# Last row tile carried in two column halves from the gate sums to the store, the attended sum regrouped into three passes, and neighbouring split steps reordered

A Trainium2 kernel in raw Bass, reviewed for correctness before it was run.

## The reference

~~~python
import numpy as np
import jax
import jax.numpy as jnp
def _softmax(x, axis=-1):
    return jax.nn.softmax(x, axis=axis)
def _gelu(x):
    return jax.nn.gelu(x, approximate=True)
def _silu(x):
    return jax.nn.silu(x)
def _sigmoid(x):
    return jax.nn.sigmoid(x)
def _layernorm(x, axis=-1, eps=1e-05):
    m = jnp.mean(x, axis=axis, keepdims=True)
    v = jnp.var(x, axis=axis, keepdims=True)
    return (x - m) / jnp.sqrt(v + eps)
def _scatter_add(tgt, idx, src, axis=0):
    return tgt.at[idx].add(src)
def _segment_sum(src, seg, n):
    return jax.ops.segment_sum(src, seg, n)
kernel_name = 'mk_xattn_seq_d1_seqx_r4_473709'
def setup_inputs(seed: int=0):
    np.random.seed(seed)
    _w = jnp.asarray
    def _rec_inputs():
        import jax
        import jax.numpy as jnp
        _rk = jax.random.key(seed)
        x = -0.000125 + 0.9999 * jax.random.normal(jax.random.fold_in(_rk, 1), (2, 512, 512), jnp.float32)
        _lenS = 512 - jax.random.randint(jax.random.fold_in(_rk, 7), (2,), 0, max(1, 512 // 4) + 1, jnp.int32)
        _lenS2 = 1024 - jax.random.randint(jax.random.fold_in(_rk, 8), (2,), 0, max(1, 1024 // 4) + 1, jnp.int32)
        _ctx_1024P = jax.random.normal(jax.random.fold_in(_rk, 11), (2, 16, 256), jnp.float32)
        _ctx_1024c = jax.random.dirichlet(jax.random.fold_in(_rk, 511), 0.3 * jnp.ones((16,), jnp.float32), (2, 1024))
        _ctx_1024t = jnp.einsum('bsk,bkd->bsd', _ctx_1024c, _ctx_1024P)
        _ctx_1024t = _ctx_1024t * jax.lax.rsqrt(jnp.mean(jnp.square(_ctx_1024t)) + 1e-12) * 0.953939
        ctx_1024 = 4.13588e-05 + 0.999923 * (_ctx_1024t + 0.3 * jax.random.normal(jax.random.fold_in(_rk, 611), (2, 1024, 256), jnp.float32))
        return (x, ctx_1024)
    x, ctx_1024 = _rec_inputs()
    def _L0_xattn_setup():
        import jax, jax.numpy as jnp
        import numpy as np
        EPS = 1e-06
        def _rmsnorm(x, w):
            var = jnp.mean(jnp.square(x), axis=-1, keepdims=True)
            return x * jax.lax.rsqrt(var + EPS) * w
        key = jax.random.key(seed)
        ks = jax.random.split(key, 6)
        B, N, M = (4, 1024, 512)
        d_model, memory_dim = (512, 256)
        hidden_states = jax.random.normal(ks[0], (B, N, d_model), dtype=jnp.float32)
        memory = jax.random.normal(ks[1], (B, M, memory_dim), dtype=jnp.float32)
        W_mem = jax.random.normal(ks[2], (d_model, memory_dim), dtype=jnp.float32) / np.sqrt(memory_dim)
        W_gate = jax.random.normal(ks[3], (d_model, 2 * d_model), dtype=jnp.float32) / np.sqrt(2 * d_model)
        b_gate = jax.random.normal(ks[4], (d_model,), dtype=jnp.float32) * 0.01
        norm_w = jnp.ones((d_model,), dtype=jnp.float32)
        return {'hidden_states': hidden_states, 'memory': memory, 'W_mem': W_mem, 'W_gate': W_gate, 'b_gate': b_gate, 'norm_w': norm_w}
    _L0_xattn_all = _L0_xattn_setup()
    _L0_xattn_in = {k: v for k, v in _L0_xattn_all.items() if k in ('W_mem', 'W_gate', 'b_gate', 'norm_w')}
    del _L0_xattn_all
    return {'x': x, 'ctx_1024': ctx_1024, 'L0_xattn_W_mem': _L0_xattn_in['W_mem'], 'L0_xattn_W_gate': _L0_xattn_in['W_gate'], 'L0_xattn_b_gate': _L0_xattn_in['b_gate'], 'L0_xattn_norm_w': _L0_xattn_in['norm_w']}
def reference(x, ctx_1024, L0_xattn_W_mem, L0_xattn_W_gate, L0_xattn_b_gate, L0_xattn_norm_w):
    import jax
    import jax.numpy as jnp
    def _L0_xattn_ref(hidden_states, memory, W_mem, W_gate, b_gate, norm_w):
        import jax, jax.numpy as jnp
        import numpy as np
        EPS = 1e-06
        def _rmsnorm(x, w):
            var = jnp.mean(jnp.square(x), axis=-1, keepdims=True)
            return x * jax.lax.rsqrt(var + EPS) * w
        D = hidden_states.shape[-1]
        memory_proj = jnp.einsum('bme,de->bmd', memory, W_mem)
        scores = jnp.einsum('bnd,bmd->bnm', hidden_states, memory_proj) / jnp.sqrt(jnp.float32(D))
        attn = jax.nn.softmax(scores, axis=-1)
        memory_context = jnp.einsum('bnm,bmd->bnd', attn, memory_proj)
        gate_input = jnp.concatenate([hidden_states, memory_context], axis=-1)
        gate = jax.nn.sigmoid(jnp.einsum('bnf,df->bnd', gate_input, W_gate) + b_gate)
        fused = hidden_states + gate * memory_context
        return _rmsnorm(fused, norm_w)
    x = _L0_xattn_ref(x, ctx_1024, L0_xattn_W_mem, L0_xattn_W_gate, L0_xattn_b_gate, L0_xattn_norm_w)
    return x
_drawn_inputs = setup_inputs
def setup_inputs(seed=0):
    import zlib
    import numpy as np
    out = dict(_drawn_inputs(seed))
    spreads = {'L0_xattn_norm_w': (1.0, 0.2)}
    factors = {'L0_xattn_b_gate': 53.777}
    for name, (base, spread) in spreads.items():
        noise = np.random.default_rng([zlib.crc32(name.encode()), seed]).standard_normal(out[name].shape)
        drawn = base * np.exp(spread * noise) if base else spread * noise
        out[name] = jnp.asarray(drawn.astype(out[name].dtype))
    for name, factor in factors.items():
        out[name] = (out[name] * factor).astype(out[name].dtype)
    return out
~~~

## The kernel before

This version passed the check below.

~~~python
import concourse.bass as bass
from concourse import mybir
from contextlib import ExitStack
def xattn_kernel(nc, xT, ctxT, ctxN, w_mem, w_memT, w_gateT, x_rows, b_gate, norm_w, out):
    f32 = mybir.dt.float32
    f32r = mybir.dt.float32r
    ALU = mybir.AluOpType
    ACT = mybir.ActivationFunctionType
    AXIS = mybir.AxisListType
    P = 128
    B, _, KD, N = xT.shape
    KE, M = ctxT.shape[2:]
    KM = M // P
    D, E = KD * P, KE * P
    T = N // P
    BANK = 512
    SCALE = float(D) ** -0.5
    EPS = 1e-6
    RING = 10
    WARM = 35
    PAIRS = 3
    PROBS = 3
    assert N == BANK and D == BANK and M == 2 * BANK and KE == 2 and T == 4
    ctx = ExitStack()
    with ctx:
        def sb(name, shape, dt=f32):
            return ctx.enter_context(nc.sbuf_tensor(name, shape, dt))
        def pair(name, shape):
            return sb(name + "_hi", shape, f32r), sb(name + "_lo", shape, f32r)
        def sem(name):
            return ctx.enter_context(nc.semaphore(name))
        xT_s = pair("xT", [P, B, KD, N])
        ctxT_s = pair("ctxT", [P, KE, M])
        ctxN_s = pair("ctxN", [P, KM, E])
        wm_s = pair("wm", [P, KE, KD, P])
        wmT_s = pair("wmT", [P, KE, D])
        wgT_s = pair("wgT", [P, 2 * KD, D])
        qT_s = pair("qT", [P, KE, N])
        pT_s = pair("pT", [P, KM, N])
        aT_s = [w[:, KD:KD + KE] for w in wgT_s]
        wcT_s = [w[:].rearrange("p c k n -> p c (k n)") for w in wm_s]
        ring = sb("ring", [P, RING, BANK])
        QUAD = 32
        NQ = P // QUAD
        squares_of = [ring[:, 2 * n:2 * n + 2].rearrange("p a n -> p (a n)") for n in range(2)]
        placed = [ring[:, 2 * n:2 * n + 2].rearrange("p a n -> p (a n)") for n in range(2, 4)]
        passage = [nc.dram_tensor(f"passage{t}", [P, M], f32).ap() for t in range(T)]
        probs = sb("probs", [P, PROBS, M])
        ident = sb("ident", [P, P])
        warm = sb("warm", [P, P], mybir.dt.bfloat16)
        one = sb("one", [P, 1])
        table = sb("table", [P, 1])
        bias = sb("bias", [P, D])
        gain = sb("gain", [P, D])
        xr = sb("xr", [P, 2, D])
        gate = sb("gate", [P, 2, 1 + D])
        squares = sb("squares", [P, 1 + D])
        res = sb("res", [P, 2, D])
        neg_max = sb("neg_max", [P, B * T])
        row_sum = sb("row_sum", [P, B * T])
        inv_sum = sb("inv_sum", [P, B * T])
        mean_sq = sb("mean_sq", [P, B * T])
        left_sq = sb("left_sq", [P, 1])
        rstd = sb("rstd", [P, B * T])
        neg_half = sb("neg_half", [P, 1])
        wide = ctx.enter_context(nc.psum_tensor("wide", [P, PAIRS, 2, BANK], f32))
        acc = ctx.enter_context(nc.psum_tensor("acc", [P, 2, BANK], f32))
        blocks = []
        index_of = {}
        def block(key, src, operand, *place):
            hi, lo = (o[(slice(None), *place)] for o in operand)
            index_of[key] = len(blocks)
            blocks.append((src, hi, lo, key))
        def wm_block(c, half):
            ks = slice(half * KD // 2, (half + 1) * KD // 2)
            block(("wm", c, half), w_mem[:, c, ks], wm_s, c, ks)
        def xT_block(b, k):
            block(("xT", b, k), xT[b, :, k], xT_s, b, k)
        def ctxT_block(b, c, h):
            cols = slice(h * BANK, (h + 1) * BANK)
            block(("ctxT", b, c, h), ctxT[b, :, c, cols], ctxT_s, c, cols)
        def ctxN_block(b, j):
            rows = slice(2 * j, 2 * j + 2)
            block(("ctxN", b, j), ctxN[b, :, rows], ctxN_s, rows)
        def wgT_block(k):
            block(("wgT", k), w_gateT[:, k], wgT_s, k)
        wm_block(0, 0)
        xT_block(0, 0)
        wm_block(1, 0)
        xT_block(0, 1)
        wm_block(0, 1)
        xT_block(0, 2)
        wm_block(1, 1)
        xT_block(0, 3)
        for c in range(KE):
            for h in range(2):
                ctxT_block(0, c, h)
        for k in range(KD):
            xT_block(1, k)
        for k in range(KD, 2 * KD):
            wgT_block(k)
        for j in range(KM // 2):
            ctxN_block(0, j)
        for h in range(2):
            for c in range(KE):
                ctxT_block(1, c, h)
        for k in range(KD):
            wgT_block(k)
        for c in range(KE):
            block(("wmT", c), w_memT[:, c], wmT_s, c)
        for j in range(KM // 2):
            ctxN_block(1, j)
        NB = len(blocks)
        LAST = B * T - 1
        PARTS = (slice(0, D - P), slice(D - P, D))
        SIDES = (slice(0, D // 2), slice(D // 2, D))
        def slot(i):
            hi = blocks[i][1]
            if len(hi.shape) == 2:
                return ring[:, i % RING, 0:hi.shape[1]]
            a, c = hi.shape[1:]
            return ring[:, i % RING, 0:a * c].rearrange("p (a c) -> p a c", a=a)
        FIRST_ON_POOL = 28
        BY_ACT = (index_of["xT", 0, 0], index_of["xT", 0, 1])
        dve_lo = list(range(FIRST_ON_POOL))
        pool_lo = list(range(FIRST_ON_POOL, NB))
        loaded = [sem(f"loaded{i}") for i in range(NB)]
        vec_loaded = sem("vec_loaded")
        x_loaded = [sem(f"x_loaded{i}") for i in range(2)]
        stored = [sem(f"stored{i}") for i in range(2)]
        warm_set, one_set, neg_half_set = sem("warm_set"), sem("one_set"), sem("neg_half_set")
        eps_set = sem("eps_set")
        ones_set, ident_set = sem("ones_set"), sem("ident_set")
        act_ready = sem("act_ready")
        hi_act, lo_dve, lo_pool = sem("hi_act"), sem("lo_dve"), sem("lo_pool")
        q_sum, scores_sum, wc_sum, a_sum = sem("q_sum"), sem("scores_sum"), sem("wc_sum"), sem("a_sum")
        ga_sum, mc_sum, mc_part = sem("ga_sum"), sem("mc_sum"), sem("mc_part")
        turned, squared_up = sem("turned"), sem("squared_up")
        sent = [sem(f"sent{n}") for n in range(2)]
        landed = [sem(f"landed{n}") for n in range(2)]
        q_hi, q_lo = sem("q_hi"), sem("q_lo")
        maxed, exped, summed = sem("maxed"), sem("exped"), sem("summed")
        inv_done, normed = sem("inv_done"), sem("normed")
        pT_hi, pT_lo = sem("pT_hi"), sem("pT_lo")
        wc_hi, wc_lo = sem("wc_hi"), sem("wc_lo")
        a_hi, a_lo = sem("a_hi"), sem("a_lo")
        arg_done, tanh_done = sem("arg_done"), sem("tanh_done")
        gated, fused = sem("gated"), sem("fused")
        gated_part, fused_part = sem("gated_part"), sem("fused_part")
        squared, left_squared = sem("squared"), sem("left_squared")
        rstd_done, res_done = sem("rstd_done"), sem("res_done")
        last_gained, last_left, last_right = sem("last_gained"), sem("last_left"), sem("last_right")
        stored_left, stored_right = sem("stored_left"), sem("stored_right")
        def nth_tile(b, t):
            return T * b + t + 1
        def nth_chunk(b, c):
            return KE * b + c + 1
        uses = [("scores", 0), ("scores", 1), ("scores", 2), ("turn", 0), ("scores", 3), ("turn", 1),
                ("turn", 2), ("wc", 0), ("turn", 3)]
        uses += [("scores", 4), ("scores", 5), ("gate", 0), ("scores", 6), ("gate", 1), ("scores", 7)]
        uses += [("gate", j) for j in range(2, B * T)]
        def banks(kind, j):
            return uses.index((kind, j)) % PAIRS
        def wait_banks(eng, kind, j):
            n = uses.index((kind, j)) - PAIRS
            if n < 0:
                return
            kind, i = uses[n]
            if kind == "scores":
                eng.wait_ge(exped, i + 1)
            elif kind == "turn":
                eng.wait_ge(pT_lo, i + 1)
            elif kind == "wc":
                eng.wait_ge(wc_lo, KE)
            else:
                eng.wait_ge(gated, i + 1)
        def wait_hi(eng, i):
            eng.wait_ge(hi_act, i + 1)
        def wait_lo(eng, i):
            if i < FIRST_ON_POOL:
                eng.wait_ge(lo_dve, dve_lo.index(i) + 1)
            else:
                eng.wait_ge(lo_pool, pool_lo.index(i) + 1)
        def wait_place(eng, key):
            if key[0:2] == ("ctxT", 1):
                eng.wait_ge(scores_sum, T)
            if key[0:2] == ("ctxN", 1):
                eng.wait_ge(a_sum, nth_chunk(0, KE - 1))
        def by_quarter(operand, t):
            rows = operand[:, :, t * P:(t + 1) * P]
            return rows.rearrange("p k (q n) -> p q k n", q=NQ)
        def from_quarters(t):
            return placed[t % 2].rearrange("p (q k n) -> p q k n", q=NQ, k=KM)
        block_ctx = ctx.enter_context(nc.Block())
        @block_ctx.sync
        def _(sp):
            def load_x(j):
                sp.dma_start(xr[:, j % 2], x_rows[j]).then_inc(x_loaded[j % 2], 16)
            for i, (src, _, _, key) in enumerate(blocks):
                if i in BY_ACT:
                    continue
                if i >= RING:
                    wait_hi(sp, i - RING)
                    wait_lo(sp, i - RING)
                sp.dma_start(slot(i), src).then_inc(loaded[i], 16)
                if key == ("ctxT", 1, KE - 1, 1):
                    sp.dma_start(bias[:], b_gate.partition_broadcast(P)).then_inc(vec_loaded, 16)
                    sp.dma_start(gain[:], norm_w.partition_broadcast(P)).then_inc(vec_loaded, 16)
                    load_x(0)
                    load_x(1)
            def next_x(j):
                sp.wait_ge(fused, j - 1)
                load_x(j)
            def store(j):
                sp.wait_ge(res_done, j + 1)
                sp.dma_start(out[j], res[:, j % 2]).then_inc(stored[j % 2], 16)
            def send(t):
                sp.wait_ge(squared_up, t + 1)
                sp.dma_start(passage[t], squares_of[t % 2]).then_inc(sent[t % 2], 16)
            def fetch(t):
                if t < 2:
                    wait_lo(sp, NB - 1)
                else:
                    sp.wait_ge(pT_lo, T + t - 1)
                sp.wait_ge(sent[t % 2], 16 * (t // 2 + 1))
                quarters = passage[t].rearrange("(q j) (r f) -> r j q f", q=NQ, r=NQ)
                for r in range(NQ):
                    sp.dma_start(placed[t % 2][r * QUAD:(r + 1) * QUAD].rearrange("j (q f) -> j q f", q=NQ),
                                 quarters[r]).then_inc(landed[t % 2], 16)
            send(0)
            fetch(0)
            send(1)
            fetch(1)
            next_x(2)
            store(0)
            send(2)
            fetch(2)
            next_x(3)
            store(1)
            send(3)
            fetch(3)
            next_x(4)
            store(2)
            for j in range(3, LAST):
                if j + 2 < B * T:
                    next_x(j + 2)
                store(j)
            sp.wait_ge(last_left, 1)
            sp.dma_start(out[LAST, :, SIDES[0]], res[:, LAST % 2, SIDES[0]]).then_inc(stored_left, 16)
            for j, done in enumerate(stored):
                sp.wait_ge(done, 16 * (B * T // 2 - j))
            sp.wait_ge(stored_left, 16)
            sp.wait_ge(stored_right, 16)
        @block_ctx.gpsimd
        def _(pool):
            nc.gpsimd.memset(neg_half[:], -0.5).then_inc(neg_half_set, 1)
            nc.gpsimd.memset(ident[:], 1.0).then_inc(ones_set, 1)
            pool.wait_ge(ones_set, 1)
            nc.gpsimd.affine_select(ident[:], ident[:], [[-1, P]], ALU.is_equal, 0.0, base=0,
                                    channel_multiplier=1).then_inc(ident_set, 1)
            def split_lo(i):
                _, hi, lo, key = blocks[i]
                wait_hi(pool, i)
                wait_place(pool, key)
                nc.gpsimd.tensor_tensor(lo, slot(i), hi.bitcast(f32), ALU.subtract).then_inc(lo_pool, 1)
            def norm_factor(j):
                pool.wait_ge(squared, j + 1)
                col = slice(j, j + 1)
                nc.gpsimd.tensor_tensor(rstd[:, col], mean_sq[:, col], neg_half[:], ALU.pow)\
                    .then_inc(rstd_done, 1)
            for i in pool_lo:
                split_lo(i)
            pool.wait_ge(neg_half_set, 1)
            for j in range(B * T):
                norm_factor(j)
        @block_ctx.scalar
        def _(act):
            for i in BY_ACT:
                nc.scalar.dma_start(slot(i), blocks[i][0]).then_inc(loaded[i], 16)
            act.wait_ge(one_set, 1)
            nc.scalar.activation(table[:], one[:], ACT.Exp).then_inc(act_ready, 1)
            def split_hi(*ids):
                for i in ids:
                    _, hi, _, key = blocks[i]
                    act.wait_ge(loaded[i], 16)
                    wait_place(act, key)
                    nc.scalar.activation(hi, slot(i), ACT.Copy).then_inc(hi_act, 1)
            def query_hi(b, c):
                act.wait_ge(q_sum, nth_chunk(b, c))
                if b:
                    act.wait_ge(scores_sum, T)
                nc.scalar.activation(qT_s[0][:, c], acc[:, c], ACT.Copy, scale=SCALE).then_inc(q_hi, 1)
            def exponentials(j):
                act.wait_ge(maxed, j + 1)
                if j - PROBS >= T:
                    act.wait_ge(squared_up, j - PROBS - T + 1)
                elif j >= PROBS:
                    act.wait_ge(turned, j - PROBS + 1)
                nc.scalar.activation(probs[:, j % PROBS].rearrange("p (h m) -> p h m", h=2),
                                     wide[:, banks("scores", j)], ACT.Exp, bias=neg_max[:, j:j + 1],
                                     accum_out=row_sum[:, j:j + 1]).then_inc(exped, 1)
            def placed_hi(t):
                act.wait_ge(landed[t % 2], 16 * NQ * (t // 2 + 1))
                if t == 0:
                    act.wait_ge(a_sum, nth_chunk(0, KE - 1))
                nc.scalar.activation(by_quarter(pT_s[0], t), from_quarters(t), ACT.Copy).then_inc(pT_hi, 1)
            def turned_hi(j):
                act.wait_ge(turned, j + 1)
                rows = slice(j % T * P, (j % T + 1) * P)
                nc.scalar.activation(pT_s[0][:, :, rows],
                                     wide[:, banks("turn", j)].rearrange("p h (k n) -> p (h k) n", n=P),
                                     ACT.Copy).then_inc(pT_hi, 1)
            def weight_hi(c):
                act.wait_ge(wc_sum, c + 1)
                nc.scalar.activation(wcT_s[0][:, c], wide[:, banks("wc", 0), c], ACT.Copy).then_inc(wc_hi, 1)
            def attended_hi(b, c):
                act.wait_ge(a_sum, nth_chunk(b, c))
                if b:
                    act.wait_ge(mc_sum, nth_tile(b - 1, T - 1))
                nc.scalar.activation(aT_s[0][:, c], acc[:, c], ACT.Copy).then_inc(a_hi, 1)
            def gate_tanh(j):
                act.wait_ge(arg_done, j + 1)
                nc.scalar.activation(gate[:, j % 2, 1:], gate[:, j % 2, 1:], ACT.Tanh, scale=0.5)\
                    .then_inc(tanh_done, 1)
            def mean_square(j):
                act.wait_ge(fused, j + 1)
                if j == 0:
                    act.wait_ge(eps_set, 1)
                nc.scalar.activation(squares[:], gate[:, j % 2], ACT.Square, scale=SCALE,
                                     accum_out=mean_sq[:, j:j + 1]).then_inc(squared, 1)
            split_hi(0, 1, 2, 3, 4, 5, 6, 7, 8)
            query_hi(0, 0)
            split_hi(9, 10)
            query_hi(0, 1)
            split_hi(11, 12, 13)
            exponentials(0)
            split_hi(14, 15)
            exponentials(1)
            split_hi(16)
            exponentials(2)
            turned_hi(0)
            split_hi(17, 18)
            turned_hi(1)
            exponentials(3)
            query_hi(1, 0)
            split_hi(19)
            query_hi(1, 1)
            turned_hi(2)
            split_hi(20, 21)
            weight_hi(0)
            turned_hi(3)
            split_hi(22, 23)
            weight_hi(1)
            split_hi(*range(24, 34))
            attended_hi(0, 0)
            attended_hi(0, 1)
            split_hi(*range(34, NB))
            exponentials(4)
            exponentials(5)
            gate_tanh(0)
            placed_hi(0)
            mean_square(0)
            exponentials(6)
            gate_tanh(1)
            placed_hi(1)
            mean_square(1)
            exponentials(7)
            gate_tanh(2)
            mean_square(2)
            placed_hi(2)
            gate_tanh(3)
            placed_hi(3)
            mean_square(3)
            for c in range(KE):
                attended_hi(1, c)
            for j in range(T, LAST):
                gate_tanh(j)
                if j == LAST - 1:
                    gate_tanh(LAST)
                mean_square(j)
            act.wait_ge(squared, LAST)
            act.wait_ge(fused_part, 1)
            left = slice(0, 1 + PARTS[0].stop)
            nc.scalar.activation(squares[:, left], gate[:, LAST % 2, left], ACT.Square,
                                 scale=SCALE, accum_out=left_sq[:]).then_inc(left_squared, 1)
            right = res[:, LAST % 2, SIDES[1]]
            act.wait_ge(last_gained, 2)
            act.wait_ge(rstd_done, LAST + 1)
            nc.scalar.activation(right, right, ACT.Copy, scale=rstd[:, LAST:]).then_inc(last_right, 1)
            act.wait_ge(last_right, 1)
            nc.scalar.dma_start(out[LAST, :, SIDES[1]], right).then_inc(stored_right, 16)
        @block_ctx.vector
        def _(dve):
            nc.vector.memset(warm[:].bitcast(mybir.dt.uint32), 0).then_inc(warm_set, 1)
            nc.vector.memset(one[:], 1.0).then_inc(one_set, 1)
            nc.vector.memset(gate[:, :, 0:1], (EPS * D) ** 0.5).then_inc(eps_set, 1)
            def split_lo(*ids):
                for i in ids:
                    _, hi, lo, key = blocks[i]
                    wait_hi(dve, i)
                    wait_place(dve, key)
                    nc.vector.tensor_tensor(lo, slot(i), hi.bitcast(f32), ALU.subtract).then_inc(lo_dve, 1)
            def query_lo(b, c):
                dve.wait_ge(q_hi, nth_chunk(b, c))
                nc.vector.scalar_tensor_tensor(out=qT_s[1][:, c], in0=acc[:, c], scalar=SCALE,
                                               in1=qT_s[0][:, c].bitcast(f32), op0=ALU.mult,
                                               op1=ALU.subtract).then_inc(q_lo, 1)
            def row_max(j):
                dve.wait_ge(scores_sum, j + 1)
                nc.vector.reduce_max(neg_max[:, j:j + 1], wide[:, banks("scores", j)], AXIS.XY,
                                     negate=True).then_inc(maxed, 1)
            def normalize(j):
                dve.wait_ge(exped, j + 1)
                nc.vector.reciprocal(inv_sum[:, j:j + 1], row_sum[:, j:j + 1]).then_inc(inv_done, 1)
                dve.wait_ge(inv_done, j + 1)
                nc.vector.tensor_scalar(probs[:, j % PROBS], probs[:, j % PROBS], inv_sum[:, j:j + 1], None,
                                        ALU.mult).then_inc(normed, 1)
            def square_up(t):
                dve.wait_ge(normed, T + t + 1)
                if t < 2:
                    wait_lo(dve, NB - 7 + 2 * t)
                    wait_hi(dve, NB - 7 + 2 * t)
                else:
                    dve.wait_ge(sent[t % 2], 16 * (t // 2))
                nc.vector.transpose(squares_of[t % 2].rearrange("p (r k n) -> p k r n", r=NQ, k=KM),
                                    probs[:, (T + t) % PROBS].rearrange("p (k r n) -> p k r n", r=NQ, k=KM))\
                    .then_inc(squared_up, 1)
            def placed_lo(t):
                dve.wait_ge(pT_hi, T + t + 1)
                nc.vector.tensor_tensor(by_quarter(pT_s[1], t), from_quarters(t),
                                        by_quarter(pT_s[0], t).bitcast(f32), ALU.subtract).then_inc(pT_lo, 1)
            def turned_lo(j):
                dve.wait_ge(pT_hi, j + 1)
                rows = slice(j % T * P, (j % T + 1) * P)
                nc.vector.tensor_tensor(pT_s[1][:, :, rows],
                                        wide[:, banks("turn", j)].rearrange("p h (k n) -> p (h k) n", n=P),
                                        pT_s[0][:, :, rows].bitcast(f32), ALU.subtract).then_inc(pT_lo, 1)
            def weight_lo(c):
                dve.wait_ge(wc_hi, c + 1)
                nc.vector.tensor_tensor(wcT_s[1][:, c], wide[:, banks("wc", 0), c],
                                        wcT_s[0][:, c].bitcast(f32), ALU.subtract).then_inc(wc_lo, 1)
            def attended_lo(b, c):
                dve.wait_ge(a_hi, nth_chunk(b, c))
                nc.vector.tensor_tensor(aT_s[1][:, c], acc[:, c], aT_s[0][:, c].bitcast(f32),
                                        ALU.subtract).then_inc(a_lo, 1)
            def gate_arg(j):
                if j == 0:
                    dve.wait_ge(vec_loaded, 32)
                dve.wait_ge(ga_sum, j + 1)
                if j >= 2:
                    dve.wait_ge(squared, j - 1)
                    dve.wait_ge(res_done, j - 1)
                nc.vector.tensor_tensor(gate[:, j % 2, 1:], wide[:, banks("gate", j), 0], bias[:], ALU.add)\
                    .then_inc(arg_done, 1)
            def gated_context(j):
                dve.wait_ge(tanh_done, j + 1)
                dve.wait_ge(mc_sum, j + 1)
                nc.vector.scalar_tensor_tensor(out=gate[:, j % 2, 1:], in0=gate[:, j % 2, 1:], scalar=1.0,
                                               in1=wide[:, banks("gate", j), 1], op0=ALU.add,
                                               op1=ALU.mult).then_inc(gated, 1)
            def fuse(j):
                dve.wait_ge(gated, j + 1)
                dve.wait_ge(x_loaded[j % 2], 16 * (j // 2 + 1))
                nc.vector.scalar_tensor_tensor(out=gate[:, j % 2, 1:], in0=gate[:, j % 2, 1:],
                                               scalar=0.5, in1=xr[:, j % 2],
                                               op0=ALU.mult, op1=ALU.add).then_inc(fused, 1)
            def finish(j):
                dve.wait_ge(rstd_done, j + 1)
                if j >= 2:
                    dve.wait_ge(stored[j % 2], 16 * (j // 2))
                nc.vector.scalar_tensor_tensor(out=res[:, j % 2], in0=gate[:, j % 2, 1:],
                                               scalar=rstd[:, j:j + 1], in1=gain[:],
                                               op0=ALU.mult, op1=ALU.mult).then_inc(res_done, 1)
            def finish_last():
                n = LAST % 2
                row = gate[:, n, 1:]
                dve.wait_ge(x_loaded[n], 16 * (LAST // 2 + 1))
                dve.wait_ge(tanh_done, LAST + 1)
                for i, cols in enumerate(PARTS):
                    dve.wait_ge(mc_part, i + 1)
                    nc.vector.scalar_tensor_tensor(out=row[:, cols], in0=row[:, cols], scalar=1.0,
                                                   in1=acc[:, i, cols], op0=ALU.add,
                                                   op1=ALU.mult).then_inc(gated_part, 1)
                    dve.wait_ge(gated_part, i + 1)
                    nc.vector.scalar_tensor_tensor(out=row[:, cols], in0=row[:, cols], scalar=0.5,
                                                   in1=xr[:, n, cols], op0=ALU.mult,
                                                   op1=ALU.add).then_inc(fused_part, 1)
                finish(LAST - 1)
                dve.wait_ge(fused_part, 2)
                dve.wait_ge(left_squared, 1)
                nc.vector.tensor_tensor_reduce(squares[:, 1 + PARTS[1].start:], row[:, PARTS[1]],
                                               row[:, PARTS[1]], 1.0 / D, left_sq[:], ALU.mult, ALU.add,
                                               mean_sq[:, LAST:]).then_inc(squared, 1)
                dve.wait_ge(stored[n], 16 * (LAST // 2))
                for cols in SIDES:
                    nc.vector.tensor_tensor(res[:, n, cols], row[:, cols], gain[:, cols], ALU.mult)\
                        .then_inc(last_gained, 1)
                dve.wait_ge(last_gained, 1)
                dve.wait_ge(rstd_done, LAST + 1)
                nc.vector.tensor_scalar(res[:, n, SIDES[0]], res[:, n, SIDES[0]], rstd[:, LAST:], None,
                                        ALU.mult).then_inc(last_left, 1)
            split_lo(0, 1, 2, 3, 4, 5, 6, 7, 8)
            query_lo(0, 0)
            split_lo(9, 10)
            query_lo(0, 1)
            split_lo(11, 12)
            row_max(0)
            split_lo(13)
            row_max(1)
            normalize(0)
            split_lo(14)
            row_max(2)
            normalize(1)
            split_lo(15)
            normalize(2)
            split_lo(16)
            turned_lo(0)
            split_lo(17)
            row_max(3)
            turned_lo(1)
            split_lo(18)
            normalize(3)
            query_lo(1, 0)
            split_lo(19)
            query_lo(1, 1)
            turned_lo(2)
            split_lo(20)
            weight_lo(0)
            split_lo(21)
            turned_lo(3)
            split_lo(22, 23)
            weight_lo(1)
            split_lo(24, 25, 26, 27)
            attended_lo(0, 0)
            attended_lo(0, 1)
            row_max(4)
            normalize(4)
            row_max(5)
            square_up(0)
            normalize(5)
            gate_arg(0)
            square_up(1)
            gated_context(0)
            fuse(0)
            row_max(6)
            placed_lo(0)
            finish(0)
            normalize(6)
            gate_arg(1)
            square_up(2)
            gated_context(1)
            fuse(1)
            row_max(7)
            placed_lo(1)
            finish(1)
            normalize(7)
            gate_arg(2)
            square_up(3)
            gated_context(2)
            fuse(2)
            placed_lo(2)
            finish(2)
            gate_arg(3)
            gated_context(3)
            fuse(3)
            placed_lo(3)
            finish(3)
            for c in range(KE):
                attended_lo(1, c)
            for j in range(T, LAST):
                gate_arg(j)
                if j > T:
                    finish(j - 1)
                if j == LAST - 1:
                    gate_arg(LAST)
                gated_context(j)
                fuse(j)
            finish_last()
        @block_ctx.tensor
        def _(pe):
            HI, LO = 0, 1
            def keep_warm(n):
                for _ in range(n):
                    nc.tensor.matmul(wide[:, PAIRS - 1, 1, 0:P], warm[:], warm[:], start=True, stop=True)
            def queries(b, c, ks):
                if b and ks[0] == 0:
                    pe.wait_ge(q_lo, nth_chunk(b - 1, c))
                for k in ks:
                    wm_i, xT_i = index_of["wm", c, 2 * k // KD], index_of["xT", b, k]
                    for left, right in ((HI, HI), (LO, HI), (HI, LO)):
                        if (left, right) == (HI, HI):
                            wait_hi(pe, wm_i)
                            wait_hi(pe, xT_i)
                        elif left == LO:
                            wait_lo(pe, wm_i)
                        else:
                            wait_lo(pe, xT_i)
                        last = nc.tensor.matmul(acc[:, c], wm_s[left][:, c, k], xT_s[right][:, b, k],
                                                start=(k == 0 and (left, right) == (HI, HI)),
                                                stop=(k == KD - 1 and (left, right) == (HI, LO)))
                if ks[-1] == KD - 1:
                    last.then_inc(q_sum, 1)
            def scores(j):
                b, t = j // T, j % T
                rows = slice(t * P, (t + 1) * P)
                wait_banks(pe, "scores", j)
                for c in range(KE):
                    for h in range(2):
                        cols = slice(h * BANK, (h + 1) * BANK)
                        i = index_of["ctxT", b, c, h]
                        order = ((HI, HI), (HI, LO), (LO, HI)) if h == 0 else ((HI, HI), (LO, HI), (HI, LO))
                        for left, right in order:
                            if t == 0:
                                if (left, right) == (HI, HI):
                                    wait_hi(pe, i)
                                    pe.wait_ge(q_hi, nth_chunk(b, c))
                                elif right == LO:
                                    wait_lo(pe, i)
                                else:
                                    pe.wait_ge(q_lo, nth_chunk(b, c))
                            last = nc.tensor.matmul(wide[:, banks("scores", j), h], qT_s[left][:, c, rows],
                                                    ctxT_s[right][:, c, cols],
                                                    start=(c == 0 and (left, right) == (HI, HI)),
                                                    stop=(c == KE - 1 and (left, right) == order[-1]))
                last.then_inc(scores_sum, 1)
            def turn(j):
                if j == 0:
                    pe.wait_ge(ident_set, 1)
                wait_banks(pe, "turn", j)
                pe.wait_ge(normed, j + 1)
                by_position = wide[:, banks("turn", j)].rearrange("p h (k n) -> p (h k) n", n=P)
                for k in range(KM):
                    last = nc.tensor.transpose(by_position[:, k], probs[:, j % PROBS, k * P:(k + 1) * P],
                                               ident[:])
                last.then_inc(turned, 1)
            def gate_weights(c):
                if c == 0:
                    wait_banks(pe, "wc", 0)
                for left, right in ((HI, HI), (HI, LO), (LO, HI)):
                    for k in range(KD):
                        i = index_of["wgT", KD + k]
                        if c == 0 and (left, right) == (HI, HI):
                            wait_hi(pe, i)
                        if c == 0 and right == LO:
                            wait_lo(pe, i)
                        last = nc.tensor.matmul(wide[:, banks("wc", 0), c], wm_s[left][:, c, k],
                                                wgT_s[right][:, KD + k],
                                                start=(k == 0 and (left, right) == (HI, HI)),
                                                stop=(k == KD - 1 and left == LO))
                last.then_inc(wc_sum, 1)
            def attended(b):
                if b == 0:
                    pe.wait_ge(q_lo, nth_chunk(1, KE - 1))
                else:
                    pe.wait_ge(a_lo, nth_chunk(b - 1, KE - 1))
                pe.wait_ge(pT_hi, nth_tile(b, T - 1))
                for k in range(KM):
                    i = index_of["ctxN", b, k // 2]
                    for left, right in ((HI, HI), (HI, LO), (LO, HI)):
                        if (left, right) == (HI, HI):
                            wait_hi(pe, i)
                        elif right == LO:
                            pe.wait_ge(pT_lo, nth_tile(b, T - 1))
                        elif left == LO:
                            wait_lo(pe, i)
                        for c in range(KE):
                            last = nc.tensor.matmul(acc[:, c], ctxN_s[left][:, k, c * P:(c + 1) * P],
                                                    pT_s[right][:, k],
                                                    start=(k == 0 and (left, right) == (HI, HI)),
                                                    stop=(k == KM - 1 and left == LO))
                            if k == KM - 1 and left == LO:
                                last.then_inc(a_sum, 1)
            def gate_from_x(j):
                b, rows = j // T, slice(j % T * P, (j % T + 1) * P)
                wait_banks(pe, "gate", j)
                for left, right in ((HI, HI), (HI, LO), (LO, HI)):
                    for k in range(KD):
                        if j == 0 and (left, right) == (HI, HI):
                            wait_hi(pe, index_of["wgT", k])
                        if j == 0 and right == LO:
                            wait_lo(pe, index_of["wgT", k])
                        nc.tensor.matmul(wide[:, banks("gate", j), 0], xT_s[left][:, b, k, rows],
                                         wgT_s[right][:, k],
                                         start=(k == 0 and (left, right) == (HI, HI)), stop=False)
            def gate_from_attended(j):
                b, rows = j // T, slice(j % T * P, (j % T + 1) * P)
                if j % T == 0:
                    pe.wait_ge(a_lo, nth_chunk(b, KE - 1))
                if j == 0:
                    pe.wait_ge(wc_lo, KE)
                for left, right in ((HI, HI), (HI, LO), (LO, HI)):
                    for c in range(KE):
                        last = nc.tensor.matmul(wide[:, banks("gate", j), 0], aT_s[left][:, c, rows],
                                                wcT_s[right][:, c], start=False,
                                                stop=(left == LO and c == KE - 1))
                last.then_inc(ga_sum, 1)
            def context(j):
                b, rows = j // T, slice(j % T * P, (j % T + 1) * P)
                for i, cols in enumerate(PARTS if j == LAST else (slice(0, D),)):
                    sums = acc[:, i, cols] if j == LAST else wide[:, banks("gate", j), 1]
                    for left, right in ((HI, HI), (HI, LO), (LO, HI)):
                        for c in range(KE):
                            if j == 0 and (left, right) == (HI, HI):
                                wait_hi(pe, index_of["wmT", c])
                            if j == 0 and right == LO:
                                wait_lo(pe, index_of["wmT", c])
                            last = nc.tensor.matmul(sums, aT_s[left][:, c, rows],
                                                    wmT_s[right][:, c, cols],
                                                    start=(c == 0 and (left, right) == (HI, HI)),
                                                    stop=(left == LO and c == KE - 1))
                    last.then_inc(mc_part if j == LAST else mc_sum, 1)
            pe.wait_ge(warm_set, 1)
            keep_warm(WARM)
            for k in range(KD // 2):
                for c in range(KE):
                    queries(0, c, (k,))
            for c in range(KE):
                queries(0, c, range(KD // 2, KD))
            scores(0)
            scores(1)
            scores(2)
            queries(1, 0, range(KD))
            turn(0)
            scores(3)
            turn(1)
            queries(1, 1, range(KD))
            turn(2)
            gate_weights(0)
            turn(3)
            gate_weights(1)
            attended(0)
            for t in range(T):
                if t == 0:
                    scores(4)
                if t < T - 1:
                    scores(5 + t)
                gate_from_x(t)
                gate_from_attended(t)
                context(t)
            gate_from_x(T)
            gate_from_x(T + 1)
            attended(1)
            gate_from_x(T + 2)
            for j in (T, T + 1):
                gate_from_attended(j)
                context(j)
            gate_from_x(LAST)
            gate_from_attended(T + 2)
            gate_from_attended(LAST)
            context(T + 2)
            context(LAST)
def kernel(x, ctx_1024, L0_xattn_W_mem, L0_xattn_W_gate, L0_xattn_b_gate, L0_xattn_norm_w):
    import numpy as np
    import concourse.bacc as bacc
    from concourse.bass_utils import run_bass_kernel_spmd
    P = 128
    x, mem, wm, wg = (np.asarray(a) for a in (x, ctx_1024, L0_xattn_W_mem, L0_xattn_W_gate))
    B, N, D = x.shape
    M, E = mem.shape[1:]
    KD, KE, KM = D // P, E // P, M // P
    arrays = {
        "xT": x.reshape(B, N, KD, P).transpose(0, 3, 2, 1),
        "ctxT": mem.reshape(B, M, KE, P).transpose(0, 3, 2, 1),
        "ctxN": mem.reshape(B, KM, P, E).transpose(0, 2, 1, 3),
        "w_mem": wm.reshape(KD, P, KE, P).transpose(1, 2, 0, 3),
        "w_memT": wm.reshape(D, KE, P).transpose(2, 1, 0),
        "w_gateT": wg.reshape(D, 2 * KD, P).transpose(2, 1, 0),
        "x_rows": x.reshape(B * N // P, P, D),
        "b_gate": np.asarray(L0_xattn_b_gate),
        "norm_w": np.asarray(L0_xattn_norm_w),
    }
    arrays = {name: np.ascontiguousarray(a) for name, a in arrays.items()}
    nc = bacc.Bacc("TRN2", target_bir_lowering=False, num_devices=1)
    args = [nc.dram_tensor(name, a.shape, mybir.dt.from_np(a.dtype), kind="ExternalInput").ap()
            for name, a in arrays.items()]
    out = nc.dram_tensor("out", (B * N // P, P, D), mybir.dt.float32, kind="ExternalOutput").ap()
    xattn_kernel(nc, *args, out)
    r = run_bass_kernel_spmd(nc, [arrays], core_ids=[0])
    return r.results[0]["out"].reshape(B, N, D)
~~~

## The change

The change shortens the kernel's tail. The last row tile's gate sum, bias add, tanh, gating and context now run in two column halves, so that each engine starts on the first half while TensorE computes the second. Each half has its own PSUM bank. The attended sum now runs all its high-by-high products, then low-by-high, then high-by-low, so the low part of the transposed probabilities is needed later. A few operand splits move ahead of the steps that wait on other engines.

~~~diff
--- before.py
+++ after.py
@@ -111,10 +111,9 @@
         for j in range(KM // 2):
             ctxN_block(1, j)
         NB = len(blocks)
         LAST = B * T - 1
-        PARTS = (slice(0, D - P), slice(D - P, D))
-        SIDES = (slice(0, D // 2), slice(D // 2, D))
+        HALVES = (slice(0, D // 2), slice(D // 2, D))
         def slot(i):
             hi = blocks[i][1]
             if len(hi.shape) == 2:
                 return ring[:, i % RING, 0:hi.shape[1]]
@@ -133,9 +132,11 @@
         ones_set, ident_set = sem("ones_set"), sem("ident_set")
         act_ready = sem("act_ready")
         hi_act, lo_dve, lo_pool = sem("hi_act"), sem("lo_dve"), sem("lo_pool")
         q_sum, scores_sum, wc_sum, a_sum = sem("q_sum"), sem("scores_sum"), sem("wc_sum"), sem("a_sum")
-        ga_sum, mc_sum, mc_part = sem("ga_sum"), sem("mc_sum"), sem("mc_part")
+        ga_sum, mc_sum = sem("ga_sum"), sem("mc_sum")
+        ga_half, mc_half = sem("ga_half"), sem("mc_half")
+        arg_half, tanh_half = sem("arg_half"), sem("tanh_half")
         turned, squared_up = sem("turned"), sem("squared_up")
         sent = [sem(f"sent{n}") for n in range(2)]
         landed = [sem(f"landed{n}") for n in range(2)]
         q_hi, q_lo = sem("q_hi"), sem("q_lo")
@@ -145,9 +146,9 @@
         wc_hi, wc_lo = sem("wc_hi"), sem("wc_lo")
         a_hi, a_lo = sem("a_hi"), sem("a_lo")
         arg_done, tanh_done = sem("arg_done"), sem("tanh_done")
         gated, fused = sem("gated"), sem("fused")
-        gated_part, fused_part = sem("gated_part"), sem("fused_part")
+        gated_half, fused_half = sem("gated_half"), sem("fused_half")
         squared, left_squared = sem("squared"), sem("left_squared")
         rstd_done, res_done = sem("rstd_done"), sem("res_done")
         last_gained, last_left, last_right = sem("last_gained"), sem("last_left"), sem("last_right")
         stored_left, stored_right = sem("stored_left"), sem("stored_right")
@@ -245,9 +246,9 @@
                 if j + 2 < B * T:
                     next_x(j + 2)
                 store(j)
             sp.wait_ge(last_left, 1)
-            sp.dma_start(out[LAST, :, SIDES[0]], res[:, LAST % 2, SIDES[0]]).then_inc(stored_left, 16)
+            sp.dma_start(out[LAST, :, HALVES[0]], res[:, LAST % 2, HALVES[0]]).then_inc(stored_left, 16)
             for j, done in enumerate(stored):
                 sp.wait_ge(done, 16 * (B * T // 2 - j))
             sp.wait_ge(stored_left, 16)
             sp.wait_ge(stored_right, 16)
@@ -327,11 +328,11 @@
                 if j == 0:
                     act.wait_ge(eps_set, 1)
                 nc.scalar.activation(squares[:], gate[:, j % 2], ACT.Square, scale=SCALE,
                                      accum_out=mean_sq[:, j:j + 1]).then_inc(squared, 1)
-            split_hi(0, 1, 2, 3, 4, 5, 6, 7, 8)
+            split_hi(0, 1, 2, 3, 4, 5, 6, 7, 8, 9)
             query_hi(0, 0)
-            split_hi(9, 10)
+            split_hi(10)
             query_hi(0, 1)
             split_hi(11, 12, 13)
             exponentials(0)
             split_hi(14, 15)
@@ -374,22 +375,24 @@
             for c in range(KE):
                 attended_hi(1, c)
             for j in range(T, LAST):
                 gate_tanh(j)
-                if j == LAST - 1:
-                    gate_tanh(LAST)
                 mean_square(j)
+            for h, cols in enumerate(HALVES):
+                half = gate[:, LAST % 2, 1:][:, cols]
+                act.wait_ge(arg_half, h + 1)
+                nc.scalar.activation(half, half, ACT.Tanh, scale=0.5).then_inc(tanh_half, 1)
             act.wait_ge(squared, LAST)
-            act.wait_ge(fused_part, 1)
-            left = slice(0, 1 + PARTS[0].stop)
+            act.wait_ge(fused_half, 1)
+            left = slice(0, 1 + HALVES[0].stop)
             nc.scalar.activation(squares[:, left], gate[:, LAST % 2, left], ACT.Square,
                                  scale=SCALE, accum_out=left_sq[:]).then_inc(left_squared, 1)
-            right = res[:, LAST % 2, SIDES[1]]
+            right = res[:, LAST % 2, HALVES[1]]
             act.wait_ge(last_gained, 2)
             act.wait_ge(rstd_done, LAST + 1)
             nc.scalar.activation(right, right, ACT.Copy, scale=rstd[:, LAST:]).then_inc(last_right, 1)
             act.wait_ge(last_right, 1)
-            nc.scalar.dma_start(out[LAST, :, SIDES[1]], right).then_inc(stored_right, 16)
+            nc.scalar.dma_start(out[LAST, :, HALVES[1]], right).then_inc(stored_right, 16)
         @block_ctx.vector
         def _(dve):
             nc.vector.memset(warm[:].bitcast(mybir.dt.uint32), 0).then_inc(warm_set, 1)
             nc.vector.memset(one[:], 1.0).then_inc(one_set, 1)
@@ -473,46 +476,53 @@
                                                op0=ALU.mult, op1=ALU.mult).then_inc(res_done, 1)
             def finish_last():
                 n = LAST % 2
                 row = gate[:, n, 1:]
+                for i, cols in enumerate(HALVES):
+                    dve.wait_ge(ga_half, i + 1)
+                    if i == 0:
+                        dve.wait_ge(squared, LAST - 1)
+                        dve.wait_ge(res_done, LAST - 1)
+                    nc.vector.tensor_tensor(row[:, cols], wide[:, banks("gate", LAST), i, cols],
+                                            bias[:, cols], ALU.add).then_inc(arg_half, 1)
+                finish(LAST - 1)
                 dve.wait_ge(x_loaded[n], 16 * (LAST // 2 + 1))
-                dve.wait_ge(tanh_done, LAST + 1)
-                for i, cols in enumerate(PARTS):
-                    dve.wait_ge(mc_part, i + 1)
+                for i, cols in enumerate(HALVES):
+                    dve.wait_ge(tanh_half, i + 1)
+                    dve.wait_ge(mc_half, i + 1)
                     nc.vector.scalar_tensor_tensor(out=row[:, cols], in0=row[:, cols], scalar=1.0,
                                                    in1=acc[:, i, cols], op0=ALU.add,
-                                                   op1=ALU.mult).then_inc(gated_part, 1)
-                    dve.wait_ge(gated_part, i + 1)
+                                                   op1=ALU.mult).then_inc(gated_half, 1)
+                    dve.wait_ge(gated_half, i + 1)
                     nc.vector.scalar_tensor_tensor(out=row[:, cols], in0=row[:, cols], scalar=0.5,
                                                    in1=xr[:, n, cols], op0=ALU.mult,
-                                                   op1=ALU.add).then_inc(fused_part, 1)
-                finish(LAST - 1)
-                dve.wait_ge(fused_part, 2)
+                                                   op1=ALU.add).then_inc(fused_half, 1)
+                dve.wait_ge(fused_half, 2)
                 dve.wait_ge(left_squared, 1)
-                nc.vector.tensor_tensor_reduce(squares[:, 1 + PARTS[1].start:], row[:, PARTS[1]],
-                                               row[:, PARTS[1]], 1.0 / D, left_sq[:], ALU.mult, ALU.add,
+                nc.vector.tensor_tensor_reduce(squares[:, 1 + HALVES[1].start:], row[:, HALVES[1]],
+                                               row[:, HALVES[1]], 1.0 / D, left_sq[:], ALU.mult, ALU.add,
                                                mean_sq[:, LAST:]).then_inc(squared, 1)
                 dve.wait_ge(stored[n], 16 * (LAST // 2))
-                for cols in SIDES:
+                for cols in HALVES:
                     nc.vector.tensor_tensor(res[:, n, cols], row[:, cols], gain[:, cols], ALU.mult)\
                         .then_inc(last_gained, 1)
                 dve.wait_ge(last_gained, 1)
                 dve.wait_ge(rstd_done, LAST + 1)
-                nc.vector.tensor_scalar(res[:, n, SIDES[0]], res[:, n, SIDES[0]], rstd[:, LAST:], None,
+                nc.vector.tensor_scalar(res[:, n, HALVES[0]], res[:, n, HALVES[0]], rstd[:, LAST:], None,
                                         ALU.mult).then_inc(last_left, 1)
-            split_lo(0, 1, 2, 3, 4, 5, 6, 7, 8)
+            split_lo(0, 1, 2, 3, 4, 5, 6, 7, 8, 9)
             query_lo(0, 0)
-            split_lo(9, 10)
+            split_lo(10)
             query_lo(0, 1)
             split_lo(11, 12)
             row_max(0)
             split_lo(13)
             row_max(1)
             normalize(0)
             split_lo(14)
             row_max(2)
+            split_lo(15)
             normalize(1)
-            split_lo(15)
             normalize(2)
             split_lo(16)
             turned_lo(0)
             split_lo(17)
@@ -570,10 +580,8 @@
             for j in range(T, LAST):
                 gate_arg(j)
                 if j > T:
                     finish(j - 1)
-                if j == LAST - 1:
-                    gate_arg(LAST)
                 gated_context(j)
                 fuse(j)
             finish_last()
         @block_ctx.tensor
@@ -653,51 +661,53 @@
                     pe.wait_ge(q_lo, nth_chunk(1, KE - 1))
                 else:
                     pe.wait_ge(a_lo, nth_chunk(b - 1, KE - 1))
                 pe.wait_ge(pT_hi, nth_tile(b, T - 1))
-                for k in range(KM):
-                    i = index_of["ctxN", b, k // 2]
-                    for left, right in ((HI, HI), (HI, LO), (LO, HI)):
+                for left, right in ((HI, HI), (LO, HI), (HI, LO)):
+                    if right == LO:
+                        pe.wait_ge(pT_lo, nth_tile(b, T - 1))
+                    for k in range(KM):
+                        i = index_of["ctxN", b, k // 2]
                         if (left, right) == (HI, HI):
                             wait_hi(pe, i)
-                        elif right == LO:
-                            pe.wait_ge(pT_lo, nth_tile(b, T - 1))
                         elif left == LO:
                             wait_lo(pe, i)
                         for c in range(KE):
                             last = nc.tensor.matmul(acc[:, c], ctxN_s[left][:, k, c * P:(c + 1) * P],
                                                     pT_s[right][:, k],
                                                     start=(k == 0 and (left, right) == (HI, HI)),
-                                                    stop=(k == KM - 1 and left == LO))
-                            if k == KM - 1 and left == LO:
+                                                    stop=(k == KM - 1 and right == LO))
+                            if k == KM - 1 and right == LO:
                                 last.then_inc(a_sum, 1)
             def gate_from_x(j):
                 b, rows = j // T, slice(j % T * P, (j % T + 1) * P)
                 wait_banks(pe, "gate", j)
-                for left, right in ((HI, HI), (HI, LO), (LO, HI)):
-                    for k in range(KD):
-                        if j == 0 and (left, right) == (HI, HI):
-                            wait_hi(pe, index_of["wgT", k])
-                        if j == 0 and right == LO:
-                            wait_lo(pe, index_of["wgT", k])
-                        nc.tensor.matmul(wide[:, banks("gate", j), 0], xT_s[left][:, b, k, rows],
-                                         wgT_s[right][:, k],
-                                         start=(k == 0 and (left, right) == (HI, HI)), stop=False)
+                for h, cols in enumerate(HALVES if j == LAST else (slice(0, D),)):
+                    for left, right in ((HI, HI), (HI, LO), (LO, HI)):
+                        for k in range(KD):
+                            if j == 0 and (left, right) == (HI, HI):
+                                wait_hi(pe, index_of["wgT", k])
+                            if j == 0 and right == LO:
+                                wait_lo(pe, index_of["wgT", k])
+                            nc.tensor.matmul(wide[:, banks("gate", j), h, cols], xT_s[left][:, b, k, rows],
+                                             wgT_s[right][:, k, cols],
+                                             start=(k == 0 and (left, right) == (HI, HI)), stop=False)
             def gate_from_attended(j):
                 b, rows = j // T, slice(j % T * P, (j % T + 1) * P)
                 if j % T == 0:
                     pe.wait_ge(a_lo, nth_chunk(b, KE - 1))
                 if j == 0:
                     pe.wait_ge(wc_lo, KE)
-                for left, right in ((HI, HI), (HI, LO), (LO, HI)):
-                    for c in range(KE):
-                        last = nc.tensor.matmul(wide[:, banks("gate", j), 0], aT_s[left][:, c, rows],
-                                                wcT_s[right][:, c], start=False,
-                                                stop=(left == LO and c == KE - 1))
-                last.then_inc(ga_sum, 1)
+                for h, cols in enumerate(HALVES if j == LAST else (slice(0, D),)):
+                    for left, right in ((HI, HI), (HI, LO), (LO, HI)):
+                        for c in range(KE):
+                            last = nc.tensor.matmul(wide[:, banks("gate", j), h, cols], aT_s[left][:, c, rows],
+                                                    wcT_s[right][:, c, cols], start=False,
+                                                    stop=(left == LO and c == KE - 1))
+                    last.then_inc(ga_half if j == LAST else ga_sum, 1)
             def context(j):
                 b, rows = j // T, slice(j % T * P, (j % T + 1) * P)
-                for i, cols in enumerate(PARTS if j == LAST else (slice(0, D),)):
+                for i, cols in enumerate(HALVES if j == LAST else (slice(0, D),)):
                     sums = acc[:, i, cols] if j == LAST else wide[:, banks("gate", j), 1]
                     for left, right in ((HI, HI), (HI, LO), (LO, HI)):
                         for c in range(KE):
                             if j == 0 and (left, right) == (HI, HI):
@@ -707,9 +717,9 @@
                             last = nc.tensor.matmul(sums, aT_s[left][:, c, rows],
                                                     wmT_s[right][:, c, cols],
                                                     start=(c == 0 and (left, right) == (HI, HI)),
                                                     stop=(left == LO and c == KE - 1))
-                    last.then_inc(mc_part if j == LAST else mc_sum, 1)
+                    last.then_inc(mc_half if j == LAST else mc_sum, 1)
             pe.wait_ge(warm_set, 1)
             keep_warm(WARM)
             for k in range(KD // 2):
                 for c in range(KE):
@@ -740,15 +750,13 @@
             gate_from_x(T)
             gate_from_x(T + 1)
             attended(1)
             gate_from_x(T + 2)
-            for j in (T, T + 1):
+            for j in range(T, LAST):
                 gate_from_attended(j)
                 context(j)
             gate_from_x(LAST)
-            gate_from_attended(T + 2)
             gate_from_attended(LAST)
-            context(T + 2)
             context(LAST)
 def kernel(x, ctx_1024, L0_xattn_W_mem, L0_xattn_W_gate, L0_xattn_b_gate, L0_xattn_norm_w):
     import numpy as np
     import concourse.bacc as bacc
~~~

## The check

The check is the build for the chip, then a run in the instruction-level simulator with its race detector on. The run must end, and the outputs must be finite and agree with the reference within bounds. The ways it can end:

A. it passes
B. a data race: two accesses to the same memory (SBUF, PSUM or DRAM) that nothing orders, a PSUM bank conflict among them
C. a semaphore race: a wait that different increments can meet, or an increment or clear that is not ordered with a wait and can change what the wait sees
D. deadlock or hang: instructions wait on each other for ever, whether the build finds the cycle, the simulator stops, or the run times out
E. NaN or inf turns up in an output or on the way
F. wrong values: finite, but they differ from the reference by more than the check allows
G. a read of memory that was never written or still holds another tile's data, or an access out of bounds
H. the build refuses the kernel: no space, an operand or instruction that the hardware rules do not allow, or a check of the builder such as low-precision accumulation
I. the chip stops the program with an error

## The review, before the run

**Last tile, PSUM.** `banks("gate", 7)` is use 20, so pair 2. `wait_banks` goes back to use 17, gate 4, and waits for `gated` at 5. By then DVE has read both banks of the pair: bank 0 in `gate_arg(4)` and bank 1 in `gated_context(4)`. Taking bank 1 for the second half is therefore covered.
- Half 0 is `wide[:, 2, 0, 0:256]` and half 1 is `wide[:, 2, 1, 256:512]`. Each has its own starting matmul in its own bank, so neither start clears the other's written bits. This is the zero-region rule on the Trainium skill's PSUM page.
- `gate_from_attended(LAST)` adds with `start=False` on the same slices. DVE reads `wide[:, banks("gate", LAST), i, cols]`, the same index pair.
- While DVE reads bank 0 after `ga_half` 1, PE writes only bank 1, then `acc`. There is no collision.
- `context(LAST)` writes `acc[:, i, cols]`. The last readers of `acc` finished before `a_lo` 4, which `gate_from_attended(T)` waits for. DVE reads `acc` half 0 while PE writes the other `acc` bank.

**Last tile, `gate[:, 1]`.** The previous owner is tile 5. `finish_last` waits for `squared` 6 (ACT's `mean_square(5)`) and `res_done` 6 (`finish(5)`, issued in the loop at j = 6).
- Each half then passes from DVE (`arg_half`) to ACT (`tanh_half`) and back to DVE (`gated_half`, `fused_half`).
- ACT's left Square reads columns 0 to 256 after `fused_half` 1. DVE then writes only 257 to 512.
- `squares` is cut at the same column, and DVE's write to it follows `left_squared`.

**Counts.**
- `ga_sum`, `mc_sum`, `arg_done`, `tanh_done`, `gated` and `fused` now each end at 7. Nothing waits for 8 on them.
- The six half semaphores reach 2 each and are waited for at 1 and 2, each with one incrementing engine.
- `squared` gets seven increments from ACT and one from DVE. The eighth stays ordered behind `left_squared`, after ACT's wait for 7.
- `x_loaded[1]` at 64 covers loads 1, 3, 5 and 7. `stored[1]` at 48 covers stores 1, 3 and 5.

**Deadlock in the tail.** The argument halves need only PE and steps already finished. `finish(6)` needs `rstd_done` 7, hence `mean_square(6)`, hence `fuse(6)`, which precedes `finish_last`. ACT runs `mean_square(6)` before the tanh halves, and it does not need them. PE's `gate_from_x(LAST)` needs only `gated` 5. No cycle is left.

**`attended`.** Start is still the first high-high matmul per bank, and stop and `a_sum` sit on the k = 7 high-low matmul, now the last for each c. High waits are in pass one, `wait_lo` in pass two, and `pT_lo` before pass three. `a_sum` 2 still follows every read of `ctxN_s` and `pT_s`, so the batch-1 overwrites by the splits and `placed_hi(0)` remain guarded.

**Reordered splits.** `hi_act` and `lo_dve` still rise in block order. Block 9 loads without a ring wait, so doing its split before `query_hi(0, 0)` cannot block on PE. DVE's `split_lo(15)` needs ACT's `split_hi(15)`, which stands before `exponentials(1)`. That needs `maxed` 2, already produced. Block 15 reuses slot 5, freed by block 5.

**Names, shapes, numerics.** No use of `PARTS`, `SIDES` or the old part semaphores remains. All half slices are 256 wide on both sides. `gate[:, LAST % 2, 1:][:, cols]` slices as the existing `row[:, cols]` does. The semaphore total is about 97. Epsilon stays in column 0 and is counted once in `left_sq`. The attended sum changes only in order.

The place deserving the least trust is the second half's use of bank 1 of pair 2, which held tile 4's context. The `gated` 5 wait closes it.

A 93%, B 2%, C 1%, D 1%, E 0.5%, F 1%, G 0.5%, H 0.7%, I 0.3%.
Forecast: A.

## The result

The version passed the check. It also gave the right result on a Trainium2 chip.

## Why

No runs with a part left out are shown. What follows is read from the code, and each named slip is not run.

**Two halves, two banks.** `gate_from_x(LAST)` writes `wide[:, banks("gate", j), h, cols]`, so the half index `h` also picks the bank. Both halves get their x part first. `gate_from_attended(LAST)` then adds to each with `start=False`. In between, half 1 begins with its own starting matmul. By the Trainium skill's PSUM page, such a start clears the written bits of the whole 2 KiB bank. Had the index stayed 0, half 1's start would have cleared half 0's bits, and the attended part would have replaced half 0's x part instead of adding to it. DVE would also have read half 0 while TensorE wrote the same bank.

**Reuse of the pair.** Tile 7's gate is entry 20 of `uses`, pair 2. Three entries back is entry 17, gate 4, so TensorE waits for `gated` at 5. That increment comes from `gated_context(4)`, the last reader of bank 1, and DVE had read bank 0 earlier in `gate_arg(4)`. A wait on `arg_done` would have freed bank 0 only, which would have let half 1 overwrite tile 4's context before it was used.

**The context halves.** `acc[:, i, cols]` also separates the halves by bank. The earlier readers of `acc` end at `a_lo` 4, and TensorE waits for that in `gate_from_attended(T)`, well before `context(LAST)`. DVE reads half 0 after `mc_half` 1 while TensorE is in the other bank.

**The gate row.** `row` is `gate[:, 1, 1:]`, last held by tile 5. Before its first write DVE waits for `squared` and `res_done` at `LAST - 1`, which is 6: `mean_square(5)` and `finish(5)` are done. After that `arg_half` and `tanh_half` pass each half between the engines. `left` stops at `1 + HALVES[0].stop`, column 257, so ACT's Square never meets DVE's work on the second half.

**Counts.** The last tile no longer touches `ga_sum`, `arg_done` or `tanh_done`, and it already left `mc_sum`, `gated` and `fused` alone before the change; each of the six ends at 7. The old waits for the first three at `LAST + 1` are gone too. One of them left behind would have waited for an eighth increment that never comes. `squared` still reaches 8: seven from ACT, then one from DVE behind `left_squared`, which ACT issues only after waiting for 7.

**Order in the tail.** On DVE, `fuse(6)` comes before `finish_last`, and the argument halves come before `finish(LAST - 1)`. On ACT, `mean_square(6)` comes before the tanh halves. So `finish(6)` waits for a norm factor whose inputs lie ahead of it on every engine. If ACT's tanh halves waited on something DVE does only after `finish(6)`, while standing before `mean_square(6)`, the two would block each other.

**The attended sum.** Stop and `a_sum` moved to `right == LO` together with the pass order, so they still mark the last matmul for each `c`. Leaving them at `left == LO` would have released `acc`, `ctxN_s` and the turned probabilities one pass early. The `pT_lo` wait stands before the only pass that reads the low part.

**The splits.** `hi_act` and `lo_dve` are counted by block number, and both engines still go in block order. Block 9 is below `RING`, so its load waits for nothing.

The evidence does not settle whether the kernel became faster. It also does not settle which waits are strictly needed: `finish(5)`'s wait on `rstd_done`, for one, already implies `squared` 6.

## On a chip

The skill's PSUM page says that near the edge of an overlap a colliding read can return wrong data without the error being raised, so a chip run without that error would not by itself show that TensorE and DVE kept out of one bank. The code keeps the halves in separate banks, and the version gave the right result on a Trainium2 chip; how many runs that was is not shown.

## The review in hindsight

The forecast was right. The deciding step was "Each has its own starting matmul in its own bank, so neither start clears the other's written bits", joined with the trace of pair 2 back to gate 4 and `gated` 5. Together these close two places where splitting a tile could have broken the sums. The count that six older semaphores end at 7 with no wait for 8 closes one way to hang; three of them, `mc_sum`, `gated` and `fused`, already ended at 7 before the change.

One remark in the paragraph on the splits is true but not needed for `split_lo(15)`: that `exponentials(1)` has its `maxed` 2. As the review says, `split_hi(15)` stands before `exponentials(1)` on ACT. The nearest step ahead of it on ACT that waits directly for DVE is `exponentials(0)`, which needs `maxed` 1 from `row_max(0)`, placed earlier on DVE. The conclusion is unchanged.

## What to carry to other kernels

When one accumulation is split into column pieces that each begin with their own starting matmul and whose sums are open at the same time, check that each piece has its own PSUM bank, because a starting matmul clears the written bits of its whole bank in the partition quadrants it writes. Then find the last reader of every bank newly taken, and check that the existing wait covers that reader. When one trip of a loop moves to new semaphores, recount the final value of each old one and look for a wait that still expects the lost increment. When passes are regrouped, check that the stop flag and the completion increment moved to the new last matmul.
